# Two top-8 routed gated feed-forward layers around gated linear attention

A Trainium2 kernel in raw Bass, and a series of changes to it. Each change is traced through the code, then its result is given.

The kernel takes 2048 tokens in four blocks of 512, and each block runs a routed feed-forward layer, a gated linear attention and a second routed feed-forward layer, with one program per engine. The sync engine loads weight slabs into the two halves of `raw_gu` and `raw_d`, the scalar and vector engines split them into high and low parts, and the tensor engine multiplies them into eight PSUM banks. Each feed-forward layer has `CH` = 22 chunks, two halves for each of `HALF` = 11 steps, and for each chunk the gpsimd engine copies a low-rank factor into `m_st` and a mask into `mask_st`. Semaphores that count chunks, slabs or steps order everything, with `CREDIT` = 2 for the double-buffered halves. The tensor engine reads `m_st` and `mask_st` behind a wait on `staged`, and `stage` refills a half behind a wait on `gu_used`.

## The inputs

The reference program's inputs, by name, type and shape:

~~~text
L0_attn_x: float32 [2, 1024, 512]
L0_attn_Wq: float32 [512, 512]
L0_attn_Wk: float32 [512, 512]
L0_attn_Wv: float32 [512, 256]
L0_attn_Wgk1: float32 [512, 16]
L0_attn_Wgk2: float32 [16, 512]
L0_attn_bgk2: float32 [512]
L0_attn_Wg: float32 [512, 256]
L0_attn_Wnorm: float32 [64]
L0_attn_Wo: float32 [256, 512]
L0_ffn_gate_w: float32 [64, 512]
L0_ffn_mask_up_w: float32 [8, 512, 8]
L0_ffn_gate_proj_w: float32 [8, 352, 512]
L0_ffn_up_proj_w: float32 [8, 352, 512]
L0_ffn_down_proj_w: float32 [8, 512, 352]
L0_ffn_inv_map: int32 [8, 8]
~~~

## The kernel

This version passes the check below. Parts that the changes do not touch are left out, as marked.

~~~python
from contextlib import ExitStack
import numpy as np
import concourse.bass as bass
from concourse import mybir
ALU = mybir.AluOpType
ACT = mybir.ActivationFunctionType
AX = mybir.AxisListType
F32 = mybir.dt.float32
F32R = mybir.dt.float32r
I32 = mybir.dt.int32
P = 128
TOK = 2048
SEQ = 1024
D = 512
KC = D // P
NB = 512
BLOCKS = TOK // NB
BPS = SEQ // NB
NT = NB // P
E = 64
G = 8
GS = E // G
I = 352
HALF = G * I // 2 // P
CH = 2 * HALF
GW = 2 * P * KC
TOPK = 8
H = 4
DV = 64
LOW = 16
CK = 64
NCK = NB // CK
EPS = 1e-5
SCALE = float(P) ** -0.5
NORM = 1.0 / 16.0
CREDIT = 2
AT_SLABS = H + 2
GU_BLOCK = 2 * CH + AT_SLABS
GU_AT = CH
GU_F2 = CH + AT_SLABS
R_STEPS = 22
def attention_steps():
    names = [f"min{h}" for h in range(H)] + ["decay"]
    for h in range(H + 1):
        if h < H:
            names += [f"sum{h}", f"rest{h}"]
        if h:
            names += [f"last{h - 1}", f"kd{h - 1}", f"k2{h - 1}"]
    names += ["state"] + [f"state{c}{h}" for c in range(NCK) for h in range(H)]
    return names + ["gate1", "gate2", "gate3", "gate4", "sq", "norm", "og"]
STEP = {name: i + 1 for i, name in enumerate(attention_steps())}
A_STEPS = len(STEP)
XB_STEPS = 3 * NT
def build(nc, x, wgu, wdn, wat, w_gate, w_mup, w_gk1, w_gk2, bgk, wnorm, wo, inv, c_id, c_mask, c_reset, c_iota, out):
    with ExitStack() as ctx:
        def sb(name, shape, dt=F32):
            return ctx.enter_context(nc.sbuf_tensor(name, shape, dt))
        def sem(name):
            return ctx.enter_context(nc.semaphore(name))
# ... lines 60 to 69 left out
        x_lo = sb("x_lo", [P, KC, NB], F32R)
        m_all = sb("m_all", [P, 2, HALF, 2 * P])
        mask = sb("mask", [P, HALF, P])
        m_st = sb("m_st", [P, 2, 2 * P], F32R)
        mask_st = sb("mask_st", [P, 2, P], F32R)
        softT = sb("softT", [P, 2, NB], F32R)
        flatT = sb("flatT", [P, NB], F32R)
        a_hi = sb("a_hi", [P, 2, NB], F32R)
        a_lo = sb("a_lo", [P, 2, NB], F32R)
# ... lines 79 to 103 left out
        qe = sb("qe", [P, H, NB])
        k2 = sb("k2", [P, H, NB])
        k2t = sb("k2t", [P, H, NT, P])
        scm = sb("scm", [P, H, NT, P])
        vt = sb("vt", [P, NT, H * DV])
        gt = sb("gt", [P, NT, H * DV])
        dec = sb("dec", [P, H, NCK])
        state = sb("state", [P, NCK, H, DV])
        carry = sb("carry", [P, 2, H * DV])
        ms = sb("ms", [P, 16])
        rr = sb("rr", [P, 16])
        sig, t1, t2 = tmp[:, 0, :], tmp[:, 1, :], tmp[:, 2, :]
        m_raw, m_top = tmp[:, 3, 0:2 * P], tmp[:, 3, 2 * P:4 * P]
        route = tmp[:, 0:3, :].rearrange("p a b -> p (a b)").rearrange("p (t c) -> p t c", t=NT)
        w_eT = tmp[0:E, 3, :]
        kd = xn
        spl = qe
        r_a, r_b, r_c = (k2[:, i, 0:NT * E].rearrange("p (t e) -> p t e", t=NT) for i in range(3))
        z1s = k2t[0:LOW, 0, :, :].rearrange("p t c -> p (t c)")
        o_sb = k2[:, 0:2, :].rearrange("p a b -> p (a b)")
        o_w = k2[:, 2:4, :].rearrange("p a b -> p (a b)")
        o_g = tmp[:, 0:2, :].rearrange("p a b -> p (a b)")
        og_hi, og_lo = a_hi, a_lo
        e_pos, e_neg, e_rest = (tmp[:, 2 * i:2 * i + 2, :] for i in range(3))
        bank = [ctx.enter_context(nc.psum_tensor(f"bank{i}", [P, NB], F32)) for i in range(8)]
        YB, GB, UB, SB_, XB = bank[0:4], bank[4], bank[5], bank[6], bank[7]
        ld_const = sem("ld_const")
        ld_mup = sem("ld_mup")
        ld_x = sem("ld_x")
        st_out = sem("st_out")
        gu_in = [sem(f"gu_in{i}") for i in range(2)]
        d_in = [sem(f"d_in{i}") for i in range(2)]
        gu_hi_ok, gu_lo_ok = sem("gu_hi_ok"), sem("gu_lo_ok")
        d_hi_ok, d_lo_ok = sem("d_hi_ok"), sem("d_lo_ok")
        gu_used, d_used = sem("gu_used"), sem("d_used")
        pool_init, carry_zero = sem("pool_init"), sem("carry_zero")
        setup_hi, setup_lo = sem("setup_hi"), sem("setup_lo")
        perm_ok = sem("perm_ok")
        stats_ok, mv_ok, rstd_ok, xn_ok = sem("stats_ok"), sem("mv_ok"), sem("rstd_ok"), sem("xn_ok")
        ve_ok = sem("ve_ok")
        xT_ok, x_hi_ok, x_lo_ok = sem("xT_ok"), sem("x_hi_ok"), sem("x_lo_ok")
        logit_ok, logit_cp, exp_ok, wT_ok, wT_cp, flat_ok, sexp_ok, routeT_ok, route_cp = (
            sem(n) for n in ("logit_ok", "logit_cp", "exp_ok", "wT_ok", "wT_cp", "flat_ok", "sexp_ok", "routeT_ok", "route_cp"))
        rstep = sem("rstep")
        m_mm, m_masked, m_top_ok, m_ok, staged = (sem(n) for n in ("m_mm", "m_masked", "m_top_ok", "m_ok", "staged"))
        g_ok, u_ok, g_free, gu_prod, us_free, a_hi_ok, a_lo_ok = (
            sem(n) for n in ("g_ok", "u_ok", "g_free", "gu_prod", "us_free", "a_hi_ok", "a_lo_ok"))
        x_ok = sem("x_ok")
        z1_ok, z1_cp, z_ok, q_ok, lsp_a, lsp_e, lsp_ok, eb_ok, enb_ok, ed_ok = (
            sem(n) for n in ("z1_ok", "z1_cp", "z_ok", "q_ok", "lsp_a", "lsp_e", "lsp_ok", "eb_ok", "enb_ok", "ed_ok"))
        astep = sem("astep")
        vg_ok, v_cp, k2T_ok, k2_cp, sc_ok, sc_cp, sc_mask, upd_ok, o_ok, o_cp, rms_v, rms_ok, sg_ok = (
            sem(n) for n in ("vg_ok", "v_cp", "k2T_ok", "k2_cp", "sc_ok", "sc_cp", "sc_mask", "upd_ok", "o_ok", "o_cp", "rms_v", "rms_ok", "sg_ok"))
        waited = sem("waited")
        ogT_ok, og_hi_ok, og_lo_ok, wo_ok = (sem(n) for n in ("ogT_ok", "og_hi_ok", "og_lo_ok", "wo_ok"))
        x_t = x.rearrange("(b t p) d -> b p t d", p=P, t=NT)
        out_t = out.rearrange("(b t p) d -> b p t d", p=P, t=NT)
        N_CONST = 10
        def wait(eng, s, v):
            if not (isinstance(v, int) and v <= 0):
                eng.wait_ge(s, v)
        def mup_copies(half):
            m = k2[:, 1, 0:KC * E].rearrange("p (k h e) -> p k h e", k=KC, h=2)[:, :, half, :]
            return m.unsqueeze(2).broadcast_to([P, KC, 4, E // 2])
        QK = ((GB, UB), (SB_, XB), (YB[0], YB[1]), (YB[2], YB[3]))
        TB = (GB, UB, SB_, XB)
        def astep_at(t, name):
            return t * A_STEPS + STEP[name]
        def update(h, c):
            col = (h % 2) * NB // 2 + (c // 2) * DV
            return ((GB, UB), (SB_, XB))[h // 2][c % 2][:, col:col + DV]
        def settled(eng):
            eng.sem_inc(waited, 1)
        def gu_at(t, off, i):
            return t * GU_BLOCK + off + i
        block = ctx.enter_context(nc.Block())
        @block.sync
        def _(sp):
            def slab(t, off, i, half, src):
                sp.wait_ge(gu_lo_ok, gu_at(t, off, i) + 1)
                sp.dma_start(raw_gu[:, half, :], src).then_inc(gu_in[half], 16)
            def dslab(n, half, src):
                sp.wait_ge(d_lo_ok, n + 1)
                sp.dma_start(raw_d[:, half, :], src).then_inc(d_in[half], 16)
            def ffn(t, ph):
                off = GU_F2 if ph else 0
                with sp.Fori(0, HALF) as j:
                    for half in range(2):
                        slab(t, off, j * 2 + half, half, wgu[half, j])
                        dslab((t * 2 + ph) * CH + j * 2 + half, half, wdn[half, j])
            def attn(t):
                for s in range(AT_SLABS):
                    slab(t, GU_AT, s, s % 2, wat[s])
            def blk(t, more):
                ffn(t, 0)
                attn(t)
                if more:
                    sp.wait_ge(x_ok, t * XB_STEPS + NT)
                    sp.dma_start(x_in[:], x_t[t + 1]).then_inc(ld_x, 16)
                ffn(t, 1)
            sp.dma_start(x_in[:], x_t[0]).then_inc(ld_x, 16)
            sp.dma_start(ident[:], c_id).then_inc(ld_const, 16)
            sp.dma_start(mask[:].rearrange("p a b -> p (a b)"), c_mask).then_inc(ld_const, 16)
            sp.dma_start(reset[:], c_reset).then_inc(ld_const, 16)
            sp.dma_start(iota[:], c_iota).then_inc(ld_const, 16)
            sp.dma_start(gk2_s[:], w_gk2).then_inc(ld_const, 16)
            sp.dma_start(bias[:], bgk).then_inc(ld_const, 16)
            sp.dma_start(wn[:], wnorm.partition_broadcast(P)).then_inc(ld_const, 16)
            sp.dma_start(perm_i[:], inv.partition_broadcast(E)).then_inc(ld_const, 16)
            sp.dma_start(k2[:, 0, :].rearrange("p (k e) -> p k e", k=KC)[:, :, 0:E], w_gate).then_inc(ld_const, 16)
            sp.dma_start(k2[:, 0, :].rearrange("p (k e) -> p k e", k=KC)[:, :, E:E + LOW], w_gk1).then_inc(ld_const, 16)
            sp.dma_start(k2[:, 1, 0:KC * E].rearrange("p (k e) -> p k e", k=KC), w_mup).then_inc(ld_mup, 16)
            sp.dma_start(k2[:, 2:4, :], wo).then_inc(ld_mup, 16)
            blk(0, True)
            with sp.Fori(1, BLOCKS - 1) as t:
                blk(t, True)
            blk(BLOCKS - 1, False)
        @block.gpsimd
        def _(pool):
            nc.gpsimd.memset(mhalf[:], -0.5).then_inc(pool_init, 1)
            nc.gpsimd.memset(carry[:], 0.0).then_inc(carry_zero, 1)
            nc.gpsimd.memset(scm[:], 0.0).then_inc(pool_init, 1)
            def rstd_of(r):
                for i in range(NT):
                    pool.wait_ge(mv_ok, r * NT + i + 1)
                    settled(pool)
                    nc.gpsimd.tensor_scalar(ve[:, i:i + 1], mv[:, i, 1:2], EPS, None, ALU.add).then_inc(ve_ok, 1)
                    pool.wait_ge(ve_ok, r * NT + i + 1)
                    nc.gpsimd.tensor_tensor(rstd[:, i:i + 1], ve[:, i:i + 1], mhalf[:, 0:1], ALU.pow).then_inc(rstd_ok, 1)
            def stage(t, ph, j, first):
                off = GU_F2 if ph else 0
                for half in range(2):
                    pool.wait_ge(gu_used, gu_at(t, off, j * 2 + half) + 1)
                    if first:
                        pool.wait_ge(m_ok, j * 2 + half + 1)
                    settled(pool)
                    nc.gpsimd.tensor_copy(m_st[:, half, :], m_all[:, half, j, :])
                    nc.gpsimd.tensor_copy(mask_st[:, half, :], mask[:, j, :]).then_inc(staged, 1)
            def ffn(t, ph, first, more=False):
                if ph:
                    rstd_of(t * 3 + 2)
                with pool.Fori(0, HALF - 1) as j:
                    stage(t, ph, j, first)
                if more:
                    rstd_of(t * 3 + 3)
                stage(t, ph, HALF - 1, first)
            def attn(t):
                rstd_of(t * 3 + 1)
                for h in range(H):
                    pool.wait_ge(sc_cp, t * H + h + 1)
                    settled(pool)
                    nc.gpsimd.affine_select(out=scm[:, h, :, :], in_=scm[:, h, :, :], compare_op=ALU.is_ge, fill=0.0,
                                            base=0, pattern=[[0, NT], [1, P]], channel_multiplier=-1).then_inc(sc_mask, 1)
                pool.wait_ge(rms_v, t * 2 + 2)
                nc.gpsimd.tensor_tensor(rr[:], ms[:], mhalf[:], ALU.pow).then_inc(rms_ok, 1)
            def blk(t, first, more):
                ffn(t, 0, first)
                attn(t)
                ffn(t, 1, False, more)
                pool.wait_ge(x_ok, (t + 1) * XB_STEPS)
                pool.dma_start(out_t[t], x_res[:]).then_inc(st_out, 16)
            pool.wait_ge(ld_const, 16 * N_CONST)
            rstd_of(0)
            blk(0, True, True)
            with pool.Fori(1, BLOCKS - 1) as t:
                blk(t, False, True)
            blk(BLOCKS - 1, False, False)
            pool.wait_ge(st_out, 16 * BLOCKS)
        @block.scalar
        def _(act):
            def copy(dst, src):
                return nc.scalar.activation(dst, src, ACT.Copy)
            def gu(t, off, j, half):
                act.wait_ge(gu_in[half], (t * (GU_BLOCK // 2) + off // 2 + j + 1) * 16)
                act.wait_ge(gu_used, gu_at(t, off, j * 2 + half) + 1)
                copy(gu_hi[:, half, :], raw_gu[:, half, :]).then_inc(gu_hi_ok, 1)
            def dn(t, ph, j, half):
                n = (t * 2 + ph) * CH + j * 2 + half
                act.wait_ge(d_in[half], ((t * 2 + ph) * HALF + j + 1) * 16)
                act.wait_ge(d_used, n + 1)
                copy(d_hi[:, half, :], raw_d[:, half, :]).then_inc(d_hi_ok, 1)
            def ln(r):
                for i in range(NT):
                    act.wait_ge(xT_ok, r * NT + i + 1)
                    copy(x_hi[:, :, i * P:(i + 1) * P], TB[i][:].rearrange("p (k c) -> p k c", k=KC)).then_inc(x_hi_ok, 1)
            def router(p):
                act.wait_ge(logit_ok, p + 1)
                copy(r_a[:], YB[0][:].rearrange("p (t c) -> p t c", t=NT)[:, :, 0:E]).then_inc(logit_cp, 1)
                act.wait_ge(rstep, p * R_STEPS + 3)
                nc.scalar.activation(r_b[:], r_b[:], ACT.Exp).then_inc(exp_ok, 1)
                act.wait_ge(wT_ok, p + 1)
                copy(w_eT, XB[0:E, :]).then_inc(wT_cp, 1)
                act.wait_ge(rstep, p * R_STEPS + 14)
                nc.scalar.activation(r_b[:], r_b[:], ACT.Exp).then_inc(sexp_ok, 1)
                for i in range(3):
                    act.wait_ge(routeT_ok, p * 3 + i + 1)
                    dst = softT[:, i, :] if i < 2 else flatT[:]
                    copy(dst, YB[i + 1][:]).then_inc(route_cp, 1)
            def chunk(t, ph, j, half, last, first):
                off = GU_F2 if ph else 0
                n = (t * 2 + ph) * CH + j * 2 + half
                if half == 0:
                    gu(t, off, j, 1)
# ... lines 307 to 318 left out
            def ffn(t, ph, first, more=False):
                gu(t, GU_F2 if ph else 0, 0, 0)
                if ph:
                    ln(t * 3 + 2)
                router(t * 2 + ph)
                for half in range(2):
                    chunk(t, ph, 0, half, False, first)
                with act.Fori(1, HALF - 1) as j:
                    for half in range(2):
                        chunk(t, ph, j, half, False, first)
                for half in range(2):
                    chunk(t, ph, HALF - 1, half, True, first)
                if more:
                    ln(t * 3 + 3)
            def attn(t):
# ... lines 334 to 353 left out
                for i in range(NT):
                    if i < NT - 1:
                        act.wait_ge(vg_ok, t * (NT - 1) + i + 1)
                    else:
                        act.wait_ge(gu_used, gu_at(t, GU_AT, AT_SLABS) + CREDIT)
                    copy(vt[:, i, :], TB[i][:, 0:H * DV])
                    copy(gt[:, i, :], TB[i][:, H * DV:]).then_inc(v_cp, 1)
# ... lines 361 to 363 left out
                for h in range(H):
# ... lines 365 to 367 left out
                    if h == 0:
                        act.wait_ge(pool_init, 2)
                    b = YB[2 + h % 2][:].rearrange("p (t c) -> p t c", t=NT)
                    copy(scm[0:CK, h, :, 0:CK], b[0:CK, :, 0:CK])
                    copy(scm[CK:P, h, :, CK:P], b[CK:P, :, CK:P]).then_inc(sc_cp, 1)
                for i in range(2):
                    act.wait_ge(o_ok, t * 2 + i + 1)
                    copy(o_sb[:, i * NB:(i + 1) * NB], (SB_, XB)[i][:]).then_inc(o_cp, 1)
                for i in range(2):
                    act.wait_ge(ogT_ok, t * 2 + i + 1)
                    copy(og_hi[:, i, :], (GB, UB)[i][:]).then_inc(og_hi_ok, 1)
            def blk(t, first, more):
                ffn(t, 0, first)
                attn(t)
                ffn(t, 1, False, more)
# ... lines 383 to 390 left out
            ln(0)
            blk(0, True, True)
            with act.Fori(1, BLOCKS - 1) as t:
                blk(t, False, True)
            blk(BLOCKS - 1, False, False)
        @block.vector
        def _(dve):
            def tt(dst, a, b, op):
                return nc.vector.tensor_tensor(dst, a, b, op)
            def gu(t, off, j, half):
                dve.wait_ge(gu_hi_ok, gu_at(t, off, j * 2 + half) + 1)
                tt(gu_lo[:, half, :], raw_gu[:, half, :], gu_hi[:, half, :].bitcast(F32), ALU.subtract).then_inc(gu_lo_ok, 1)
            def dn(t, ph, j, half):
                dve.wait_ge(d_hi_ok, (t * 2 + ph) * CH + j * 2 + half + 1)
                tt(d_lo[:, half, :], raw_d[:, half, :], d_hi[:, half, :].bitcast(F32), ALU.subtract).then_inc(d_lo_ok, 1)
            def stats_of(r, i, src):
                nc.vector.bn_stats(stats[:, i, :], src[:, i, :]).then_inc(stats_ok, 1)
                dve.wait_ge(stats_ok, r * NT + i + 1)
                settled(dve)
                nc.vector.bn_aggr(mv[:, i, :], stats[:, i, :]).then_inc(mv_ok, 1)
            def norm(r, i, src):
                dve.wait_ge(mv_ok, r * NT + i + 1)
                dve.wait_ge(rstd_ok, r * NT + i + 1)
                nc.vector.tensor_scalar(xn[:, i, :], src[:, i, :], mv[:, i, 0:1], rstd[:, i:i + 1],
                                        ALU.subtract, ALU.mult).then_inc(xn_ok, 1)
            def low(r, i):
                dve.wait_ge(x_hi_ok, r * NT + i + 1)
                tt(x_lo[:, :, i * P:(i + 1) * P], TB[i][:].rearrange("p (k c) -> p k c", k=KC),
                   x_hi[:, :, i * P:(i + 1) * P].bitcast(F32), ALU.subtract).then_inc(x_lo_ok, 1)
            def ln_in(t):
                dve.wait_ge(ld_x, (t + 1) * 16)
                for i in range(NT):
                    stats_of(t * 3, i, x_in)
                for i in range(NT):
                    norm(t * 3, i, x_in)
            def ln_res(r, residual):
                for i in range(NT + 2):
                    if i < NT:
                        residual(i)
                        stats_of(r, i, x_res)
                    if 1 <= i <= NT:
                        norm(r, i - 1, x_res)
                    if i >= 2:
                        low(r, i - 2)
            def res_ffn(t, ph):
                src = x_res if ph else x_in
                def residual(i):
                    if i == 0:
                        dve.wait_ge(d_used, (t * 2 + ph + 1) * CH + CREDIT)
                        if not ph:
                            wait(dve, st_out, t * 16)
                    nc.vector.scalar_tensor_tensor(x_res[:, i, :], YB[i][:], 0.5, src[:, i, :], ALU.mult,
                                                   ALU.add).then_inc(x_ok, 1)
                    dve.wait_ge(x_ok, t * XB_STEPS + 2 * NT * ph + i + 1)
                return residual
            def res_attn(t):
                def residual(i):
                    dve.wait_ge(wo_ok, t * NT + i + 1)
                    tt(x_res[:, i, :], YB[i][:], x_res[:, i, :], ALU.add).then_inc(x_ok, 1)
                    dve.wait_ge(x_ok, t * XB_STEPS + NT + i + 1)
                return residual
            def chain(s, base):
                n = [0]
                def step(ins, alone=False):
                    n[0] += 1
                    ins.then_inc(s, 1)
                    dve.wait_ge(s, base + n[0])
                    if alone:
                        settled(dve)
                return step, n
            def bcast(ap, n):
                return ap.unsqueeze(len(ap.shape)).broadcast_to(list(ap.shape) + [n])
            def router(p):
# ... lines 464 to 472 left out
                step(nc.vector.reciprocal(sm, sm))
                step(tt(r_a[:], r_b[:], bcast(sm, E), ALU.mult), True)
                for i in range(NT):
                    last = nc.vector.max(top[:, i, :], r_a[:, i, :])
                step(last, True)
                for i in range(NT):
                    last = nc.vector.match_replace(r_b[:, i, :], top[:, i, :], r_a[:, i, :], 0.0)
                step(last)
                step(tt(r_c[:], r_a[:], r_b[:], ALU.subtract))
                dve.wait_ge(flat_ok, p + 1)
                step(nc.vector.tensor_copy(r_c[:], SB_[:, 0:NT * E].rearrange("p (t e) -> p t e", t=NT)))
                step(nc.vector.tensor_scalar(r_a[:], r_c[:], 0.0, -1e9, ALU.is_equal, ALU.mult))
                step(tt(r_a[:], r_a[:], r_c[:], ALU.add))
# ... lines 486 to 491 left out
                HE = E // 2
# ... lines 493 to 499 left out
                step(nc.vector.tensor_copy(rf[:, :, :, 0:HE].bitcast(F32R), flat))
                step(tt(rf[:, :, :, HE:2 * HE], flat, rf[:, :, :, 0:HE], ALU.subtract), True)
                assert n[0] == R_STEPS, n
            def chunk(t, ph, j, half, last, first):
                off = GU_F2 if ph else 0
                n = (t * 2 + ph) * CH + j * 2 + half
                if half == 0:
                    gu(t, off, j, 1)
# ... lines 508 to 510 left out
                if first:
                    dve.wait_ge(m_mm, n + 1)
                    mb = mask[:, j, :].unsqueeze(1).broadcast_to([P, 2, P])
                    tt(m_raw.rearrange("p (a c) -> p a c", a=2), XB[:, 0:2 * P].rearrange("p (a c) -> p a c", a=2),
                       mb, ALU.mult).then_inc(m_masked, 1)
                    dve.wait_ge(m_top_ok, n + 1)
                    nc.vector.tensor_copy(m_all[0:E, half, j, :], m_top[0:E, :])
                    tt(m_all[E:P, half, j, :], m_raw[E:P, :], m_top[E:P, :], ALU.subtract).then_inc(m_ok, 1)
                dve.wait_ge(g_free, n + 1)
                dve.wait_ge(u_ok, n + 1)
                tt(t1, UB[:], sig, ALU.mult).then_inc(gu_prod, 1)
                dve.wait_ge(gu_prod, n + 2)
                dve.wait_ge(gu_used, gu_at(t, off, j * 2 + half) + 1 + CREDIT)
                tt(t2, SB_[:], t1, ALU.mult).then_inc(us_free, 1)
                dve.wait_ge(us_free, n + 1)
                dve.wait_ge(a_hi_ok, n + 1)
                tt(a_lo[:, half, :], t2, a_hi[:, half, :].bitcast(F32), ALU.subtract).then_inc(a_lo_ok, 1)
            def ffn(t, ph, first, more=False):
                gu(t, GU_F2 if ph else 0, 0, 0)
                if ph:
                    ln_res(t * 3 + 2, res_attn(t))
                router(t * 2 + ph)
                with dve.Fori(0, HALF - 1) as j:
                    for half in range(2):
                        chunk(t, ph, j, half, False, first)
                if more:
                    ln_in(t + 1)
                for half in range(2):
                    chunk(t, ph, HALF - 1, half, True, first)
                if more:
                    for i in range(NT):
                        low(t * 3 + 3, i)
                if ph:
                    residual = res_ffn(t, ph)
                    for i in range(NT):
                        residual(i)
            def attn(t):
# ... lines 548 to 551 left out
                def step(name, ins):
                    assert STEP[name] == n[0] + 1, name
                    done(ins)
# ... lines 555 to 559 left out
                for h in range(H + 1):
# ... lines 561 to 565 left out
                    if h:
# ... lines 567 to 572 left out
                        step(f"last{g}", nc.vector.tensor_copy(dec[:, g, :], ep.rearrange("p (c s) -> p c s", s=CK)[:, :, CK - 1]))
                        dve.wait_ge(gu_used, gu_at(t, GU_AT, g) + 1 + CREDIT)
                        dve.wait_ge(enb_ok, t * H + g + 1)
                        step(f"kd{g}", tt(kd[:, g, :], kb[:], e_neg[:, g % 2, :], ALU.mult))
# ... lines 577 to 579 left out
                if isinstance(t, int) and t == 0:
                    dve.wait_ge(carry_zero, 1)
                step("state", nc.vector.tensor_copy(state[:, 0, :, :].rearrange("p h v -> p (h v)"), carry[:, t % BPS, :]))
                dve.wait_ge(upd_ok, (t + 1) * H)
# ... lines 584 to 612 left out
            def blk(t, first, more):
                ffn(t, 0, first)
                attn(t)
                ffn(t, 1, False, more)
            dve.sem_inc(gu_lo_ok, CREDIT)
            dve.sem_inc(d_lo_ok, CREDIT)
            dve.sem_inc(gu_prod, 1)
            dve.wait_ge(ld_const, 16 * N_CONST)
            nc.vector.tensor_copy(perm_w[:], perm_i[:]).then_inc(perm_ok, 1)
# ... lines 622 to 636 left out
            for i in range(NT):
                low(0, i)
            blk(0, True, True)
            with dve.Fori(1, BLOCKS - 1) as t:
                blk(t, False, True)
            blk(BLOCKS - 1, False, False)
        @block.tensor
        def _(pe):
            mm = nc.tensor.matmul
            def three(dst, w, xs, start, stop):
                (wh, wl), (xh, xl) = w, xs
                mm(dst, wh, xh, start=start, stop=False)
                mm(dst, wl, xh, start=False, stop=False)
                return mm(dst, wh, xl, start=False, stop=stop)
            def ln(r):
                for i in range(NT):
                    pe.wait_ge(xn_ok, r * NT + i + 1)
                    for k in range(KC):
                        last = nc.tensor.transpose(TB[i][:, k * P:(k + 1) * P], xn[:, i, k * P:(k + 1) * P], ident[:])
                    last.then_inc(xT_ok, 1)
            def logits(t, ph):
                r, p = t * 3 + 2 * ph, t * 2 + ph
                wait(pe, x_ok, t * XB_STEPS + (NT + 1 if ph else 1 - NT))
                for i in range(NT):
                    pe.wait_ge(x_lo_ok, r * NT + i + 1)
                    for k in range(KC):
                        for part in (x_hi, x_lo):
                            last = mm(YB[0][:, i * P:(i + 1) * P], part[:, k, i * P:(i + 1) * P], gate_s[:, k, :],
                                      start=(k == 0 and part is x_hi), stop=(k == KC - 1 and part is x_lo))
                last.then_inc(logit_ok, 1)
            def route_rows(p):
                pe.wait_ge(rstep, p * R_STEPS + 9)
                settled(pe)
                for i in range(NT):
                    last = nc.tensor.transpose(XB[0:E, i * P:(i + 1) * P], r_c[:, i, :], ident[:])
                last.then_inc(wT_ok, 1)
                pe.wait_ge(wT_cp, p + 1)
                for i in range(NT):
                    last = mm(SB_[:, i * E:(i + 1) * E], w_eT[:, i * P:(i + 1) * P], perm[:], start=True, stop=True)
                last.then_inc(flat_ok, 1)
                pe.wait_ge(rstep, p * R_STEPS + R_STEPS)
                for s in range(3):
                    for i in range(NT):
                        last = nc.tensor.transpose(YB[s + 1][:, i * P:(i + 1) * P], route[:, i, s * P:(s + 1) * P], ident[:])
                    last.then_inc(routeT_ok, 1)
                for i in range(3):
                    pe.wait_ge(route_cp, p * 3 + i + 1)
            def xk(k):
                return x_hi[:, k, :], x_lo[:, k, :]
            def gu(t, ph, j, half, first, between=None):
                off = GU_F2 if ph else 0
                n = (t * 2 + ph) * CH + j * 2 + half
                pe.wait_ge(gu_lo_ok, gu_at(t, off, j * 2 + half) + 1 + CREDIT)
                hi, lo = (v[:, half, :].rearrange("p (k c) -> p k c", k=KC) for v in (gu_hi, gu_lo))
                def masked():
                    wait(pe, m_masked, n)
                    for k in range(KC):
                        mm(XB[:, 0:2 * P], mup_hi[:, half, k, :], hi[:, k, :], start=(k == 0), stop=False)
                        mm(XB[:, 0:2 * P], mup_lo[:, half, k, :], hi[:, k, :], start=False, stop=False)
                        mm(XB[:, 0:2 * P], mup_hi[:, half, k, :], lo[:, k, :], start=False, stop=False)
                        last = mm(XB[:, 0:2 * P], mup_lo[:, half, k, :], lo[:, k, :], start=False, stop=(k == KC - 1))
                    last.then_inc(m_mm, 1)
                def main(b, c):
                    for k in range(KC):
                        three(b[:], (hi[:, k, c:c + P], lo[:, k, c:c + P]), xk(k), k == 0, False)
                def soft(b, c):
                    return mm(b[:], m_st[:, half, c:c + P], softT[:, half, :], start=False, stop=True)
                late = first or between
                if first and not between:
                    masked()
                wait(pe, g_free, n)
                main(GB, 0)
                if not late:
                    pe.wait_ge(staged, n + 1)
                    soft(GB, 0).then_inc(g_ok, 1)
                wait(pe, us_free, n)
                main(UB, P)
                if between:
                    between()
                    if first:
                        masked()
                if late:
                    pe.wait_ge(staged, n + 1)
                    soft(GB, 0).then_inc(g_ok, 1)
                soft(UB, P).then_inc(u_ok, 1)
                r0 = half * E
                mm(SB_[:], mask_st[r0:r0 + E, half, :], flatT[r0:r0 + E, :], start=True, stop=True).then_inc(gu_used, 1)
            def down(t, ph, j, half, start, stop):
                n = (t * 2 + ph) * CH + j * 2 + half
                pe.wait_ge(d_lo_ok, n + 1 + CREDIT)
                pe.wait_ge(a_lo_ok, n + 1)
                for i in range(NT):
                    c = slice(i * P, (i + 1) * P)
                    last = three(YB[i][:], (a_hi[:, half, c], a_lo[:, half, c]), (d_hi[:, half, :], d_lo[:, half, :]), start, stop)
                return last.then_inc(d_used, 1)
            def ffn(t, ph, first, more=False):
                if ph:
                    ln(t * 3 + 2)
                logits(t, ph)
                gu(t, ph, 0, 0, first, lambda: route_rows(t * 2 + ph))
                def pair(j, start):
                    gu(t, ph, j, 1, first)
                    down(t, ph, j, 0, start, False)
                    gu(t, ph, j + 1, 0, first)
                    down(t, ph, j, 1, False, False)
                pair(0, True)
                with pe.Fori(1, HALF - 1) as j:
                    pair(j, False)
                gu(t, ph, HALF - 1, 1, first)
                down(t, ph, HALF - 1, 0, False, False)
                if more:
                    pe.wait_ge(us_free, (t * 2 + 2) * CH)
                    ln(t * 3 + 3)
                down(t, ph, HALF - 1, 1, False, True)
            def attn(t):
                r = t * 3 + 1
                ln(r)
                pe.wait_ge(x_lo_ok, (r + 1) * NT)
                for k in range(KC):
                    last = three(XB[0:LOW, :], (k1_hi[:, k, :], k1_lo[:, k, :]), xk(k), k == 0, k == KC - 1)
                last.then_inc(z1_ok, 1)
                def head(h):
                    pe.wait_ge(gu_lo_ok, gu_at(t, GU_AT, h) + 1 + CREDIT)
                    hi, lo = (v[:, h % 2, :].rearrange("p (k c) -> p k c", k=KC) for v in (gu_hi, gu_lo))
                    for b, c, done in ((QK[h][0], 0, q_ok), (QK[h][1], P, gu_used)):
                        for k in range(KC):
                            last = three(b[:], (hi[:, k, c:c + P], lo[:, k, c:c + P]), xk(k), k == 0, k == KC - 1)
                        last.then_inc(done, 1)
                pe.wait_ge(z1_cp, t + 1)
                for h in range(H):
                    mm(YB[h][:], gk2_s[:, h * P:(h + 1) * P], z1s[:], start=True, stop=True).then_inc(z_ok, 1)
                head(0)
                head(1)
# ... lines 770 to 774 left out
                for i in range(NT):
                    c = slice(i * P, (i + 1) * P)
                    if i % 2 == 0:
                        pe.wait_ge(astep, astep_at(t, f"k2{i // 2}"))
                    for k in range(KC):
                        last = three(TB[i][:], (x_hi[:, k, c], x_lo[:, k, c]), (hi[:, k, :], lo[:, k, :]),
                                     k == 0, k == KC - 1)
                        if i == NT - 1 and k == 1:
                            last.then_inc(gu_used, 1)
                    last.then_inc(gu_used if i == NT - 1 else vg_ok, 1)
                for h in range(H):
                    if h == 0:
# ... lines 787 to 789 left out
                    for i in range(NT):
                        c = slice(i * P, (i + 1) * P)
                        last = nc.tensor.transpose(YB[h % 2][:, c], k2[:, h, c], ident[:])
                    last.then_inc(k2T_ok, 1)
                    if h >= 2:
                        pe.wait_ge(sc_cp, t * H + h - 1)
                    for i in range(NT):
                        c = slice(i * P, (i + 1) * P)
                        last = mm(YB[2 + h % 2][:, c], kd[:, h, c], qe[:, h, c], start=True, stop=True)
                    last.then_inc(sc_ok, 1)
                pe.wait_ge(v_cp, (t + 1) * NT)
                for h in range(H):
                    pe.wait_ge(k2_cp, t * H + h + 1)
                    for c in range(NCK):
                        rows = slice(c % 2 * CK, (c % 2 + 1) * CK)
                        last = mm(update(h, c), k2t[rows, h, c // 2, :],
                                  vt[rows, c // 2, h * DV:(h + 1) * DV], start=True, stop=True)
                    last.then_inc(upd_ok, 1)
                pe.wait_ge(sc_mask, (t + 1) * H)
                pe.wait_ge(astep, astep_at(t, f"state{NCK - 1}{H - 1}"))
                for i in range(NT):
                    b = (SB_, XB)[i // 2]
                    for h in range(H):
                        col = slice((i % 2) * H * DV + h * DV, (i % 2) * H * DV + (h + 1) * DV)
                        mm(b[:, col], scm[:, h, i, :], vt[:, i, h * DV:(h + 1) * DV], start=True, stop=False,
                           skip_group_check=True)
                        for half in range(2):
                            q0 = i * P + half * CK
                            last = mm(b[half * CK:(half + 1) * CK, col], qe[:, h, q0:q0 + CK], state[:, 2 * i + half, h, :],
                                      start=False, stop=True, skip_group_check=True)
                    if i % 2:
                        last.then_inc(o_ok, 1)
# ... lines 822 to 828 left out
                for i in range(NT):
                    c = slice(i * P, (i + 1) * P)
                    for v in range(2):
                        last = three(YB[i][:], (og_hi[:, v, c], og_lo[:, v, c]), (wo_hi[:, v, :], wo_lo[:, v, :]),
                                     v == 0, v == 1)
                    last.then_inc(wo_ok, 1)
            def blk(t, first, more):
                ffn(t, 0, first)
                attn(t)
                ffn(t, 1, False, more)
            pe.sem_inc(gu_used, CREDIT)
            pe.sem_inc(d_used, CREDIT)
            pe.wait_ge(ld_const, 16 * N_CONST)
            pe.wait_ge(setup_lo, 1)
            pe.wait_ge(perm_ok, 4)
            ln(0)
            blk(0, True, True)
            with pe.Fori(1, BLOCKS - 1) as t:
                blk(t, False, True)
            blk(BLOCKS - 1, False, False)
def kernel(**inputs):
# ... lines 850 to 852 left out
    def fold(w):
        return w.reshape(-1, P, w.shape[1]).transpose(1, 0, 2)
    def inner(w):
        return w.reshape(2, HALF, P, KC, P).transpose(0, 1, 4, 3, 2)
# ... lines 857 to 885 left out
    args = [nc.dram_tensor(k, v.shape, mybir.dt.from_np(v.dtype), kind="ExternalInput").ap() for k, v in arrays.items()]
    out = nc.dram_tensor("out", (TOK, D), F32, kind="ExternalOutput").ap()
# ... lines 888 to 891 left out
~~~

## The check

Each version is built for the chip and then run in the instruction-level simulator with its race detector on. The run must end, and the outputs must be finite and agree with the reference within bounds. A version can fail by a data race (a PSUM bank conflict among them), a semaphore race, a deadlock, NaN or inf, wrong values, a read of memory that it has not written, or a refusal by the build. The simulator fills memory that was never written with NaN and refuses most reads of bytes that still belong to an earlier tile.

## Change 1, to the kernel above

~~~diff
--- before.py
+++ after.py
@@ -136,7 +136,7 @@
         gu_hi_ok, gu_lo_ok = sem("gu_hi_ok"), sem("gu_lo_ok")
         d_hi_ok, d_lo_ok = sem("d_hi_ok"), sem("d_lo_ok")
         gu_used, d_used = sem("gu_used"), sem("d_used")
-        pool_init, carry_zero = sem("pool_init"), sem("carry_zero")
+        pool_init, carry_zero, mask_zero = sem("pool_init"), sem("carry_zero"), sem("mask_zero")
         setup_hi, setup_lo = sem("setup_hi"), sem("setup_lo")
         perm_ok = sem("perm_ok")
         stats_ok, mv_ok, rstd_ok, xn_ok = sem("stats_ok"), sem("mv_ok"), sem("rstd_ok"), sem("xn_ok")
@@ -222,6 +222,8 @@
         def _(pool):
             nc.gpsimd.memset(mhalf[:], -0.5).then_inc(pool_init, 1)
             nc.gpsimd.memset(carry[:], 0.0).then_inc(carry_zero, 1)
+            nc.gpsimd.memset(mask_st[:].bitcast(F32), 0.0).then_inc(mask_zero, 1)
+            pool.wait_ge(mask_zero, 1)
             nc.gpsimd.memset(scm[:], 0.0).then_inc(pool_init, 1)
             def rstd_of(r):
                 for i in range(NT):
@@ -238,7 +240,8 @@
                         pool.wait_ge(m_ok, j * 2 + half + 1)
                     settled(pool)
                     nc.gpsimd.tensor_copy(m_st[:, half, :], m_all[:, half, j, :])
-                    nc.gpsimd.tensor_copy(mask_st[:, half, :], mask[:, j, :]).then_inc(staged, 1)
+                    rows = slice(half * E, (half + 1) * E)
+                    nc.gpsimd.tensor_copy(mask_st[rows, half, :], mask[rows, j, :]).then_inc(staged, 1)
             def ffn(t, ph, first, more=False):
                 if ph:
                     rstd_of(t * 3 + 2)
@@ -719,8 +722,7 @@
                     pe.wait_ge(staged, n + 1)
                     soft(GB, 0).then_inc(g_ok, 1)
                 soft(UB, P).then_inc(u_ok, 1)
-                r0 = half * E
-                mm(SB_[:], mask_st[r0:r0 + E, half, :], flatT[r0:r0 + E, :], start=True, stop=True).then_inc(gu_used, 1)
+                mm(SB_[:], mask_st[:, half, :], flatT[:], start=True, stop=True).then_inc(gu_used, 1)
             def down(t, ph, j, half, start, stop):
                 n = (t * 2 + ph) * CH + j * 2 + half
                 pe.wait_ge(d_lo_ok, n + 1 + CREDIT)
~~~

The change zeroes `mask_st` once, has `stage` copy only the current half's 64 rows, and lets the `SB_` matmul contract all 128 rows with `flatT`. Two things are to be checked: whether `staged`, raised by the narrowed copy, still covers the full-height copy into `m_st`, and whether the other 64 rows of `mask_st` are zero and `flatT` finite whenever that matmul reads them.

In `stage` the copy into `m_st[:, half, :]` carries no semaphore, and the copy into `mask_st[rows, half, :]` follows it with no wait between. The Trainium skill, in "GPSIMD Engine Reference", states that a Q7 core starts the next Pool instruction as soon as its own share of the current one is done. The cores share out an operand sixteen rows at a time from its first row.

The `m_st` copy spans 128 rows, so core 4 reads partitions 64 to 79 of `m_all`. With `half` = 0 the narrowed copy starts at row 0 and every core keeps its own partitions. With `half` = 1 it starts at row 64, so core 0 reads partitions 64 to 79 of `mask`, and nothing makes it wait for core 4. Two cores then read the same sixteen SBUF partitions unordered, before `staged` can vouch for either copy.

The other place holds: the memset clears all of `mask_st`, each copy writes only its own 64 rows, and `copy(dst, YB[i + 1][:])` fills `flatT` whole. The collision remains, from the first trip with `half` = 1.

Verdict: it fails with a data race.

Result: the version failed with a data race.

~~~text
RaceCondition: Serialization hazard (Pool instruction with Q7 core 4 reading SBUF partitions 64-79 then Pool instruction with Q7 core 0 reading SBUF partitions 64-79): the earlier instruction is Pool instruction #20 and engine Pool is only synchronized with Pool instructions through #19 when the current instruction issues; two Q7 cores both reading, or both writing, the same 16 SBUF partitions at the same time can corrupt data and hang the Pool engine (seen on trn2 hardware). Make the Pool engine wait for the earlier instruction's completion before it issues the current one.
Earlier instruction:
I-465 :  PL TensorCopy out=[dt.float32r@m_st_set+256:[[512, 128], [1, 256]]] in=[dt.float32@m_all_set:R[Pool_tmp_470][[5632, 128], [1, 256]]] 
Current instruction:
[cut]
~~~

## Change 2, to the kernel above

~~~diff
--- before.py
+++ after.py
@@ -136,7 +136,7 @@
         gu_hi_ok, gu_lo_ok = sem("gu_hi_ok"), sem("gu_lo_ok")
         d_hi_ok, d_lo_ok = sem("d_hi_ok"), sem("d_lo_ok")
         gu_used, d_used = sem("gu_used"), sem("d_used")
-        pool_init, carry_zero = sem("pool_init"), sem("carry_zero")
+        pool_init, carry_zero, mask_zero = sem("pool_init"), sem("carry_zero"), sem("mask_zero")
         setup_hi, setup_lo = sem("setup_hi"), sem("setup_lo")
         perm_ok = sem("perm_ok")
         stats_ok, mv_ok, rstd_ok, xn_ok = sem("stats_ok"), sem("mv_ok"), sem("rstd_ok"), sem("xn_ok")
@@ -145,6 +145,7 @@
         logit_ok, logit_cp, exp_ok, wT_ok, wT_cp, flat_ok, sexp_ok, routeT_ok, route_cp = (
             sem(n) for n in ("logit_ok", "logit_cp", "exp_ok", "wT_ok", "wT_cp", "flat_ok", "sexp_ok", "routeT_ok", "route_cp"))
         rstep = sem("rstep")
+        m_staged = sem("m_staged")
         m_mm, m_masked, m_top_ok, m_ok, staged = (sem(n) for n in ("m_mm", "m_masked", "m_top_ok", "m_ok", "staged"))
         g_ok, u_ok, g_free, gu_prod, us_free, a_hi_ok, a_lo_ok = (
             sem(n) for n in ("g_ok", "u_ok", "g_free", "gu_prod", "us_free", "a_hi_ok", "a_lo_ok"))
@@ -222,6 +223,8 @@
         def _(pool):
             nc.gpsimd.memset(mhalf[:], -0.5).then_inc(pool_init, 1)
             nc.gpsimd.memset(carry[:], 0.0).then_inc(carry_zero, 1)
+            nc.gpsimd.memset(mask_st[:].bitcast(F32), 0.0).then_inc(mask_zero, 1)
+            pool.wait_ge(mask_zero, 1)
             nc.gpsimd.memset(scm[:], 0.0).then_inc(pool_init, 1)
             def rstd_of(r):
                 for i in range(NT):
@@ -236,9 +239,12 @@
                     pool.wait_ge(gu_used, gu_at(t, off, j * 2 + half) + 1)
                     if first:
                         pool.wait_ge(m_ok, j * 2 + half + 1)
+                    pool.wait_ge(staged, (t * 2 + ph) * CH + j * 2 + half + 1)
                     settled(pool)
-                    nc.gpsimd.tensor_copy(m_st[:, half, :], m_all[:, half, j, :])
-                    nc.gpsimd.tensor_copy(mask_st[:, half, :], mask[:, j, :]).then_inc(staged, 1)
+                    nc.gpsimd.tensor_copy(m_st[:, half, :], m_all[:, half, j, :]).then_inc(m_staged, 1)
+                    pool.wait_ge(m_staged, (t * 2 + ph) * CH + j * 2 + half + 1)
+                    rows = slice(half * E, (half + 1) * E)
+                    nc.gpsimd.tensor_copy(mask_st[rows, half, :], mask[rows, j, :]).then_inc(staged, 1)
             def ffn(t, ph, first, more=False):
                 if ph:
                     rstd_of(t * 3 + 2)
@@ -262,6 +268,7 @@
                 ffn(t, 1, False, more)
                 pool.wait_ge(x_ok, (t + 1) * XB_STEPS)
                 pool.dma_start(out_t[t], x_res[:]).then_inc(st_out, 16)
+            pool.sem_inc(staged, 1)
             pool.wait_ge(ld_const, 16 * N_CONST)
             rstd_of(0)
             blk(0, True, True)
@@ -707,7 +714,7 @@
                 wait(pe, g_free, n)
                 main(GB, 0)
                 if not late:
-                    pe.wait_ge(staged, n + 1)
+                    pe.wait_ge(staged, n + 2)
                     soft(GB, 0).then_inc(g_ok, 1)
                 wait(pe, us_free, n)
                 main(UB, P)
@@ -716,11 +723,10 @@
                     if first:
                         masked()
                 if late:
-                    pe.wait_ge(staged, n + 1)
+                    pe.wait_ge(staged, n + 2)
                     soft(GB, 0).then_inc(g_ok, 1)
                 soft(UB, P).then_inc(u_ok, 1)
-                r0 = half * E
-                mm(SB_[:], mask_st[r0:r0 + E, half, :], flatT[r0:r0 + E, :], start=True, stop=True).then_inc(gu_used, 1)
+                mm(SB_[:], mask_st[:, half, :], flatT[:], start=True, stop=True).then_inc(gu_used, 1)
             def down(t, ph, j, half, start, stop):
                 n = (t * 2 + ph) * CH + j * 2 + half
                 pe.wait_ge(d_lo_ok, n + 1 + CREDIT)
~~~

The change zeroes `mask_st`, copies 64 rows per half behind a new `m_staged` wait, offsets `staged` by one, and contracts all 128 rows into `SB_`. Two things are to be checked: whether the `staged` counts in `stage` and `gu` agree for every chunk with the initial increment, and whether the uncopied rows of `mask_st` are zero whenever the `SB_` matmul reads them.

Before chunk n, `staged` holds the initial 1 plus one increment for each of the n chunks already copied. The wait in `stage`, `(t * 2 + ph) * CH + j * 2 + half + 1`, equals n + 1, so it passes at n = 0 on the initial increment alone and later only when every earlier `mask_st` copy has landed. Both waits in `gu` ask for `n + 2`, which needs chunk n's own copy.

`m_staged` has no offset, so its wait for n + 1 completes the `m_st` copy before the 64-row copy is issued. What follows that copy, apart from the output DMA, is either the next `m_st` copy, behind the `staged` wait, or `rstd_of`, behind an `mv_ok` raised after the vector engine's `dve.wait_ge(u_ok, n + 1)`. No two Pool copies with different row splits overlap.

The memset clears all 128 rows of both halves, and `pool.wait_ge(mask_zero, 1)` completes it first. Slot 0 is afterwards written only in rows 0 to 63 and slot 1 only in rows 64 to 127. The other rows stay zero, and `flatT` is filled whole before `route_rows` passes its `route_cp` waits, so the extra products are zero.

Verdict: it passes the check.

Result: the version passed the check.

## Change 3, on top of change 2

~~~diff
--- before.py
+++ after.py
@@ -243,6 +243,7 @@
                     settled(pool)
                     nc.gpsimd.tensor_copy(m_st[:, half, :], m_all[:, half, j, :]).then_inc(m_staged, 1)
                     pool.wait_ge(m_staged, (t * 2 + ph) * CH + j * 2 + half + 1)
+                    settled(pool)
                     rows = slice(half * E, (half + 1) * E)
                     nc.gpsimd.tensor_copy(mask_st[rows, half, :], mask[rows, j, :]).then_inc(staged, 1)
             def ffn(t, ph, first, more=False):
@@ -714,7 +715,7 @@
                 wait(pe, g_free, n)
                 main(GB, 0)
                 if not late:
-                    pe.wait_ge(staged, n + 2)
+                    pe.wait_ge(staged, n + 1)
                     soft(GB, 0).then_inc(g_ok, 1)
                 wait(pe, us_free, n)
                 main(UB, P)
~~~

The change adds a `settled(pool)` between the `m_staged` wait and the `mask_st` copy, and lowers the `staged` wait in the `not late` branch from `n + 2` to `n + 1`. Two things are to be checked: whether that lowered wait implies that chunk `n`'s copy into `m_st` has landed before `soft` reads it, and whether the `SB_` matmul reads `mask_st` only after its copy.

`staged` starts at 1 and gains one per chunk, so a count of `n + 1` means that chunks 0 to n - 1 have landed. The `not late` branch first runs in the second feed-forward layer of block 0, since `first` makes every chunk of the first layer late and `between` makes chunk 22 late. Its first chunk is n = 23, with `half` = 1, and its wait asks for 24.

The late branch of chunk 22 already waited for `n + 2` = 24, so this wait adds nothing. In `stage`, chunk 23 waits for the same 24 before it issues the copy into `m_st[:, 1, :]`. The copy and `soft(GB, 0)` are thus released by one count, and neither `gu_lo_ok` nor `g_free` comes from that copy. `soft` reads `m_st[:, 1, 0:P]` while the copy may still be writing it.

The added `settled(pool)` only raises `waited`. The `SB_` matmul in this branch has no further `staged` wait, so its read of `mask_st` is uncovered as well; `soft(GB, 0)` comes earlier in the tensor engine's program, so the unordered read of `m_st` is met first.

Verdict: it fails with a data race.

Result: the version failed with a data race.

~~~text
RaceCondition: Single-core race (core 0)
READ(m_st) without proper synchronization with prior op WRITE(m_st) which is Pool instruction #85, but this READ is only synchronized with Pool instructions through #84.
Prior Instruction I-595 :  PL TensorCopy out=[dt.float32r@m_st_set+256:[[512, 128], [1, 256]]] in=[dt.float32@m_all_set:R[Pool_tmp_600][[5632, 128], [1, 256]]]  update:S[m_staged]++1
Current Instruction I-5701 :  PE Matmult wait:S[staged]>=24 out=[dt.float32@bank4_set:[[512, 128], [1, 512]]] in=[dt.float32r@softT_set+512:[[1024, 128], [1, 512]], dt.float32r@m_st_set+256:[[512, 128], [1, 128]]] start_tensor_calc=False stop_tensor_calc=True tile_size=(128, 128) tile_position=(0, 0)  update:S[g_ok]++1
~~~

## Change 4, to the kernel above

~~~diff
--- before.py
+++ after.py
@@ -238,7 +238,8 @@
                         pool.wait_ge(m_ok, j * 2 + half + 1)
                     settled(pool)
                     nc.gpsimd.tensor_copy(m_st[:, half, :], m_all[:, half, j, :])
-                    nc.gpsimd.tensor_copy(mask_st[:, half, :], mask[:, j, :]).then_inc(staged, 1)
+                    rows = slice(half * E, (half + 1) * E)
+                    nc.gpsimd.tensor_copy(mask_st[rows, half, :], mask[rows, j, :]).then_inc(staged, 1)
             def ffn(t, ph, first, more=False):
                 if ph:
                     rstd_of(t * 3 + 2)
~~~

The change narrows the `mask_st` copy in `stage` from all 128 partitions to the current half's 64 rows. Two things are to be checked: whether `staged`, raised by the narrowed copy, still guarantees that the preceding copy into all partitions of `m_st` has landed, and whether the rows copied are exactly those the `SB_` matmul reads through `r0`.

The copy into `m_st[:, half, :]` has no increment, and the copy that raises `staged` comes right behind it on the gpsimd queue without a wait. With both at 128 rows, each Q7 core has the same sixteen partitions in both and runs its shares in order. The narrowed copy is shared out from its own first row, which is 0 for `half` = 0 and 64 for `half` = 1.

So for `half` = 1 core 0 reads rows 64 to 79 of `mask`, while core 4 reads partitions 64 to 79 of `m_all` for the `m_st` copy. The Trainium skill says in "GPSIMD Engine Reference" that consecutive Pool instructions are no barrier between Q7 cores. Core 0 may finish rows 0 to 15 of the first copy and enter partitions 64 to 79 while core 4 is still there. The two reads of the same partitions are unordered, so the pair is broken before `staged` is raised.

The rows themselves agree: `slice(half * E, (half + 1) * E)` and `r0:r0 + E` with `r0 = half * E` both give 0 to 63 and 64 to 127. The two Pool copies still race in the first trip with `half` = 1.

Verdict: it fails with a data race.

Result: the version failed with a data race.

~~~text
RaceCondition: Serialization hazard (Pool instruction with Q7 core 4 reading SBUF partitions 64-79 then Pool instruction with Q7 core 0 reading SBUF partitions 64-79): the earlier instruction is Pool instruction #19 and engine Pool is only synchronized with Pool instructions through #18 when the current instruction issues; two Q7 cores both reading, or both writing, the same 16 SBUF partitions at the same time can corrupt data and hang the Pool engine (seen on trn2 hardware). Make the Pool engine wait for the earlier instruction's completion before it issues the current one.
Earlier instruction:
I-463 :  PL TensorCopy out=[dt.float32r@m_st_set+256:[[512, 128], [1, 256]]] in=[dt.float32@m_all_set:R[Pool_tmp_468][[5632, 128], [1, 256]]] 
Current instruction:
[cut]
~~~

## Change 5, on top of change 2

~~~diff
--- before.py
+++ after.py
@@ -223,8 +223,6 @@
         def _(pool):
             nc.gpsimd.memset(mhalf[:], -0.5).then_inc(pool_init, 1)
             nc.gpsimd.memset(carry[:], 0.0).then_inc(carry_zero, 1)
-            nc.gpsimd.memset(mask_st[:].bitcast(F32), 0.0).then_inc(mask_zero, 1)
-            pool.wait_ge(mask_zero, 1)
             nc.gpsimd.memset(scm[:], 0.0).then_inc(pool_init, 1)
             def rstd_of(r):
                 for i in range(NT):
~~~

The change removes the initial memset of `mask_st` and the gpsimd engine's wait on `mask_zero`. Two things are to be checked: whether every row of `mask_st[:, half, :]` that the `SB_` matmul contracts with `flatT` has been written before it is read, and whether no remaining instruction relies on `mask_zero` or on that wait for its order.

In the version it starts from, `stage` writes `mask_st[rows, half, :]` with `rows = slice(half * E, (half + 1) * E)`. Slot 0 thus receives only rows 0 to 63 and slot 1 only rows 64 to 127, in every chunk. The `SB_` matmul takes `mask_st[:, half, :]`, all 128 rows. The other 64 rows of each slot had one writer, the memset that is now gone.

Take chunk 0. The tensor engine waits for `staged` to reach 2, which means that the `m_st` copy and the 64-row `mask_st` copy have landed. `soft(GB, 0)` and `soft(UB, P)` read `m_st`, which is written in full. The next matmul reads rows 64 to 127 of `mask_st[:, 0, :]`, which no instruction has ever written. Those unwritten values would be multiplied by `flatT` and summed into `SB_`.

`mask_zero` had one increment and one wait, and both are removed, so nothing is left waiting for it. The `scm` memset needed no order against the memset of `mask_st`. The missing rows alone break the version, at the first `SB_` matmul.

Verdict: it reads memory that it has not written, or goes out of bounds.

Result: the version read memory that it had not written, or went out of bounds.

~~~text
RuntimeError: Attempt to read data for sbuf tensor mask_st (id: 20) accessed memory that's partially uninitialized
~~~
